# A change to a kernel

A Trainium2 kernel in Tile for eight cores. Each change is traced through the code before it is run; then its result is given, and at the end why.

## The inputs

From the reference program:

~~~python
kernel_name = 'mk_decoder_postln_d1_seqx_r8_f606eb'
~~~

The reference program's inputs, by name, type and shape, before any split over the cores:

~~~text
x: bfloat16 [1, 1024, 128]
ctx_1024: bfloat16 [1, 6404, 128]
L0_attn_qkv_w: bfloat16 [128, 384]
L0_attn_qkv_b: bfloat16 [384]
L0_attn_proj_w: bfloat16 [128, 128]
L0_attn_proj_b: bfloat16 [128]
L0_ffn_gate_w: bfloat16 [8, 128]
L0_ffn_w13_weight: bfloat16 [8, 512, 128]
L0_ffn_w2_weight: bfloat16 [8, 128, 256]
~~~

## The kernel

This version passes the check below.

~~~python
from contextlib import ExitStack
import concourse.bass as bass
from concourse import mybir
from concourse.masks import make_identity
F32 = mybir.dt.float32
F32R = mybir.dt.float32r
F16 = mybir.dt.float16
BF16 = mybir.dt.bfloat16
AF = mybir.ActivationFunctionType
ALU = mybir.AluOpType
AX = mybir.AxisListType
ET = mybir.EngineType
PSUM = bass.MemoryType.PSUM
N = 1024
F = 6404
FM = 6400
NCH = 51
E = 8
SCALE = 8.0 ** -0.5
BETA = 0.89
DEN_LO = 1e-3
DEN_HI = 1e8
def input_shard_spec():
    return {}
def kernel(tc, ins, outs):
    nc = tc.nc
    x, ctx = ins["x"], ins["ctx_1024"]
    out = outs[0]
    with (
        tc.tile_pool(name="const", bufs=1) as cp,
        tc.tile_pool(name="work", bufs=1) as wp,
        tc.tile_pool(name="pp", bufs=3) as pp,
        tc.tile_pool(name="gp", bufs=5) as gp,
        tc.tile_pool(name="po", bufs=2, space=PSUM) as po,
        tc.tile_pool(name="pm", bufs=2, space=PSUM) as pm,
        tc.manual_schedule(engines={ET.PE, ET.Activation, ET.DVE, ET.Pool}),
        ExitStack() as es,
    ):
        ps_cm = tc.tile_pool(name="ps", bufs=2, space=PSUM)
        ps = ps_cm.__enter__()
        def mtile(shape, dt=F32, name="m"):
            return pm.tile(shape, dt, name=name, tag="m")
        pid = nc.vector.partition_id()
        xT = cp.tile([128, 1, N], BF16, name="xT")
        nc.sync.dma_start_transpose(out=xT[:], in_=x[0])
        wqkv = cp.tile([128, 384], BF16, name="wqkv")
        nc.scalar.dma_start(out=wqkv[:], in_=ins["L0_attn_qkv_w"][:, :])
        bq = cp.tile([1, 384], BF16, name="bq")
        nc.scalar.dma_start(out=bq[:], in_=ins["L0_attn_qkv_b"][:].unsqueeze(0))
        wpj = cp.tile([128, 128], BF16, name="wpj")
        bp = cp.tile([1, 128], BF16, name="bp")
        bvc = cp.tile([128, 1], BF16, name="bvc")
        rt = cp.tile([128, 4, 9], F32, name="rt")
        gw = cp.tile([128, 8], BF16, name="gw")
        ctxT = cp.tile([128, 1, NCH * 128], BF16, name="ctxT")
        ctxb = cp.tile([128, NCH, 128], BF16, name="ctxb")
        w13T = cp.tile([128, 1, E * 512], BF16, name="w13T")
        w2T = cp.tile([128, 2, E * 128], BF16, name="w2T")
        nc.sync.dma_start_transpose(out=ctxT[:, :, 0:FM], in_=ctx[0, 0:FM])
        nc.sync.dma_start(out=wpj[:], in_=ins["L0_attn_proj_w"][:, :])
        nc.sync.dma_start(out=bp[:], in_=ins["L0_attn_proj_b"][:].unsqueeze(0))
        nc.sync.dma_start(out=bvc[:], in_=ins["L0_attn_qkv_b"][256:384].unsqueeze(1))
        for k in range(5):
            nc.sync.dma_start(
                out=ctxb[:, 10 * k:10 * k + 10, :],
                in_=ctx[0, 1280 * k:1280 * (k + 1)].rearrange("(c p) h -> p c h", p=128),
            )
        idf = cp.tile([128, 128], F32, name="idf")
        make_identity(nc, idf[:])
        tiny = cp.tile([1, 2], F32, name="tiny")
        nc.vector.memset(tiny, 0.0)
        warm = cp.tile([128, 256], BF16, name="warm")
        nc.vector.memset(warm[:], 0.0)
        v3 = wp.tile([128, 8, 16, 32], BF16, name="v3")
        nc.gpsimd.memset(v3[:, :, :, 16:32], 1.0)
        nc.scalar.activation(tiny[:, 0:1], tiny[:, 1:2], AF.Exp)
        wt = ps.tile([128, 2, 512], F32, name="wt", tag="s")
        for k in range(13):
            nc.tensor.matmul(wt[:, 0, 0:256], lhsT=warm[:, 0:128], rhs=warm[:, 0:256], start=True, stop=True)
        dirs = cp.tile([128, 2, 8], F32, name="dirs")
        dtmp = [dirs[:, 0], cp.tile([128, 8], F32, name="dt0")[:], cp.tile([128, 8], F32, name="dt1")[:], dirs[:, 1]]
        nc.vector.tensor_reduce(out=dirs[:, 0], in_=idf[:].rearrange("p (g d) -> p d g", d=8), axis=AX.X, op=ALU.add)
        g16 = cp.tile([128, 16], F32, name="g16")
        nc.vector.tensor_reduce(out=g16[:], in_=idf[:].rearrange("p (g d) -> p g d", d=8), axis=AX.X, op=ALU.add)
        for b in range(3):
            a = dtmp[b].rearrange("p (x s y) -> p x s y", s=2, y=1 << b)
            r = dtmp[b + 1].rearrange("p (x s y) -> p x s y", s=2, y=1 << b)
            nc.gpsimd.tensor_add(r[:, :, 0], a[:, :, 0], a[:, :, 1])
            nc.gpsimd.tensor_sub(r[:, :, 1], a[:, :, 0], a[:, :, 1])
        nc.gpsimd.tensor_scalar(dirs[:, 1], dirs[:, 1], 8.0 ** -0.5, None, ALU.mult)
        hb = cp.tile([128, 2, 4, 16], F32, name="hb")
        g4 = g16[:].rearrange("p (t l i) -> p t l i", t=2, l=2)
        dflat = dirs[:].rearrange("p s m -> p (s m)")
        for t in range(2):
            nc.gpsimd.tensor_mul(hb[:, t], dflat.unsqueeze(1).to_broadcast([128, 4, 16]),
                                 g4[:, t, 0, :].unsqueeze(2).to_broadcast([128, 4, 16]))
        lmk = cp.tile([128, 1], F32, name="lmk")
        nc.vector.tensor_reduce(out=lmk[:], in_=g4[:, :, 1, :], axis=AX.XY, op=ALU.add)
        m4 = cp.tile([128, 4], F32, name="m4")
        nc.vector.tensor_reduce(out=m4[:], in_=g4.rearrange("p t l i -> p i t l"), axis=AX.XY, op=ALU.add)
        nml = cp.tile([128, 1], F32, name="nml")
        nc.vector.tensor_scalar_mul(nml[:], lmk[:], -1.0)
        m0 = cp.tile([128, 1], F32, name="m0")
        nc.vector.tensor_scalar(m0[:], lmk[:], -1.0, 1.0, ALU.mult, ALU.add)
        g8 = cp.tile([128, 8], F32, name="g8")
        nc.vector.tensor_reduce(out=g8[:], in_=idf[:].rearrange("p (g m) -> p g m", m=16), axis=AX.X, op=ALU.add)
        bc = cp.tile([128, 2, 2, 4, 8], BF16, name="bc")
        nc.vector.memset(bc[:], 0.0)
        nc.vector.tensor_scalar_mul(bc[:, :, 1, :, 0], g8[:].rearrange("p (t i) -> p t i", t=2), -BETA / 128.0)
        m4f = cp.tile([128, 4, 128], BF16, name="m4f")
        nc.vector.tensor_copy(m4f[:], m4[:].unsqueeze(2).to_broadcast([128, 4, 128]))
        ones = cp.tile([128, 128], BF16, name="ones")
        nc.vector.memset(ones[:], 1.0)
        wq0 = cp.tile([128, 4, 2, 32], BF16, name="wq0")
        nc.vector.memset(wq0[:, :, 1, :], 0.0)
        bq0 = cp.tile([128, 4, 2, 32], BF16, name="bq0")
        nc.vector.memset(bq0[:], 0.0)
        bq2 = cp.tile([128, 4, 2, 32], BF16, name="bq2")
        nc.vector.memset(bq2[:], 0.0)
        ni0 = cp.tile([128, 128], BF16, name="ni0")
        nc.vector.tensor_scalar(ni0[:], idf[:], m0[:], -1.0, ALU.mult, ALU.mult)
        wk2 = cp.tile([128, 4, 2, 32], BF16, name="wk2")
        wq2 = cp.tile([128, 4, 2, 32], BF16, name="wq2")
        wq_v = wqkv[:, 0:128].rearrange("p (a c) -> p a c", a=4)
        wk_v = wqkv[:, 128:256].rearrange("p (a c) -> p a c", a=4)
        bq_v = bq[:, 0:128].rearrange("p (a c) -> p a c", a=4)
        for l in range(2):
            nc.vector.tensor_copy(wk2[:, :, l, :], wk_v)
            nc.vector.tensor_copy(wq2[:, :, l, :], wq_v)
            nc.scalar.copy(bq2[0:1, :, l, :], bq_v)
        nc.scalar.copy(bq0[0:1, :, 0, :], bq_v)
        def fl(t):
            return t[:].rearrange("p (u t) l c -> p u (t l c)", u=2)
        wk2f, wq2f, wq0f, bq2f, bq0f = fl(wk2), fl(wq2), fl(wq0), fl(bq2), fl(bq0)
        xo = cp.tile([128, 128], BF16, name="xo")
        nc.vector.tensor_copy(xo[:], xT[:, 0, :].rearrange("p (t r) -> p t r", r=8)[:, :, bass.ds(pid, 1)].rearrange("p t r -> p (t r)"))
        nc.vector.tensor_copy(wq0[:, :, 0, :], wq_v)
        onef = cp.tile([128, 128], F32, name="onef")
        mhalf = cp.tile([128, 1], F32, name="mhalf")
        idb = cp.tile([128, 128], BF16, name="idb")
        def late_constants():
            nc.gpsimd.memset(ctxb[:, 50, :], 0.0)
            nc.gpsimd.memset(ctxT[:, 0, FM:], 0.0)
            nc.gpsimd.memset(mhalf[:], -0.5)
            nc.gpsimd.memset(onef[:], 1.0)
            nc.gpsimd.tensor_copy(idb[:], idf[:])
            id4 = idf[:].rearrange("p (i r) -> p i r", r=32)
            nc.gpsimd.tensor_add(rt[:, :, 0:8], id4[:, :, 0:8], id4[:, :, 8:16])
            nc.gpsimd.tensor_copy(rt[:, :, 8], id4[:, :, 16])
            nc.sync.dma_start(out=ctxb[0:4, 50, :], in_=ctx[0, FM:F])
            with nc.allow_non_contiguous_dma(reason="four columns"):
                nc.sync.dma_start(out=ctxT[:, 0, FM:F], in_=ctx[0, FM:F].rearrange("a b -> b a"))
                nc.sync.dma_start(out=gw[:], in_=ins["L0_ffn_gate_w"][:, :].rearrange("e h -> h e"))
            nc.sync.dma_start_transpose(out=w13T[:], in_=ins["L0_ffn_w13_weight"].rearrange("e i h -> (e i) h"))
            nc.sync.dma_start_transpose(out=w2T[:], in_=ins["L0_ffn_w2_weight"].rearrange("e h i -> (e h) i"))
        kk = wp.tile([128, 2, N], BF16, name="kk")
        kk2 = wp.tile([128, 2, N], BF16, name="kk2")
        qq1 = wp.tile([128, 2, 4, 128], BF16, name="qq1")
        qq2 = wp.tile([128, 2, 4, 128], BF16, name="qq2")
        qh = [wp.tile([128, 128], BF16, name=f"qh{u}") for u in range(2)]
        aq = [wp.tile([128, 128], BF16, name=f"aq{u}") for u in range(2)]
        wc = [wp.tile([128, 128], BF16, name=f"wc{u}") for u in range(2)]
        ma = [wp.tile([128, 1], F32, name=f"ma{u}") for u in range(2)]
        bcf = bc[:].rearrange("p t l i d -> p (t l i d)")
        hbf = hb[:].rearrange("p t i m -> p (t i m)")
        def kproj_mm(u, lo, hi):
            kp = mtile([128, hi - lo], name="kp")
            nc.tensor.matmul(kp[:], lhsT=wk2f[:, u, :], rhs=xT[:, 0, lo:hi], start=True, stop=True)
            return kp
        def khigh(kp, n, eng):
            kh = pp.tile([128, 512], BF16, name="kh")
            if eng is nc.scalar:
                nc.scalar.copy(kh[:, 0:n], kp)
            else:
                nc.vector.tensor_copy(kh[:, 0:n], kp)
            return kh
        def ksplit(u, lo, hi, kp, kh):
            n = hi - lo
            nc.vector.scalar_tensor_tensor(
                out=kk[:, u, lo:hi], in0=kh[:, 0:n], scalar=nml[:], in1=kp, op0=ALU.mult, op1=ALU.add)
            nc.gpsimd.tensor_scalar(kk2[:, u, lo:hi], kh[:, 0:n], m0[:], lmk[:], ALU.mult, ALU.add)
        def kproj(u, lo, hi):
            kp = kproj_mm(u, lo, hi)
            ksplit(u, lo, hi, kp[:], khigh(kp[:], hi - lo, nc.vector))
        def kscale(u, kp):
            nc.vector.tensor_reduce(out=ma[u][:], in_=kp, axis=AX.X, op=ALU.add, apply_absolute_value=True)
        def kweigh(u):
            nc.vector.tensor_scalar(wc[u][:], hbf, ma[u][:], None, ALU.mult)
        def vproj_mm(b, pool):
            vp = pool.tile([128, 4, 128], F32, name="vp", tag="o" if pool is po else "m")
            for k in range(4):
                c = 4 * b + k
                nc.tensor.matmul(vp[:, k, :], lhsT=xT[:, 0, 128 * c:128 * (c + 1)], rhs=wqkv[:, 256:384], start=True, stop=True)
            return vp
        def vsplit(b, vp):
            vv = vp[:].rearrange("p c (h d) -> p c h d", d=8)
            sl = slice(4 * b, 4 * b + 4)
            nc.vector.tensor_copy(v3[:, sl, :, 0:8], vv)
            nc.vector.tensor_sub(v3[:, sl, :, 8:16], vv, v3[:, sl, :, 0:8])
        def qproj(u, pq):
            nc.tensor.matmul(pq, lhsT=wq2f[:, u, :], rhs=xo[:], start=True, stop=False)
            nc.tensor.matmul(pq, lhsT=bq2f[:, u, :], rhs=ones[:], start=False, stop=True)
            return pq
        def qsize(u, pool):
            hq = pool.tile([128, 128], F32, name="hq", tag="o" if pool is po else "m")
            nc.tensor.matmul(hq[:], lhsT=wc[u][:], rhs=qh[u][:], start=True, stop=True)
            nc.scalar.activation(aq[u][:], hq[:], AF.Abs)
        def zmat(u, pool):
            z = pool.tile([128, 128], F32, name="z", tag="o" if pool is po else "m")
            nc.tensor.matmul(z[:], lhsT=wq0f[:, u, :], rhs=xo[:], start=True, stop=False)
            nc.tensor.matmul(z[:], lhsT=bq0f[:, u, :], rhs=ones[:], start=False, stop=False)
            nc.tensor.matmul(z[:], lhsT=ni0[:], rhs=qh[u][:], start=False, stop=False)
            nc.tensor.matmul(z[:], lhsT=bcf, rhs=aq[u][:], start=False, stop=True)
            return z
        def expand(dst, src, u):
            nc.vector.tensor_mul(dst[:, u], src[u][:].unsqueeze(1).to_broadcast([128, 4, 128]), m4f[:])
        def spread(u, z):
            nc.vector.tensor_mul(qq2[:, u], z[:].unsqueeze(1).to_broadcast([128, 4, 128]), m4f[:])
        def S_half(s, u, c, w):
            a, b = ((kk, qq1), (kk2, qq2))[w]
            for t in range(2):
                nc.tensor.matmul(
                    s[:, t, :], lhsT=a[64 * t:64 * t + 64, u, 128 * c:128 * c + 128],
                    rhs=b[64 * t:64 * t + 64, u].rearrange("p i q -> p (i q)"),
                    start=(w == 0), stop=(w == 1))
        def S(u, c):
            s = ps.tile([128, 2, 512], F32, name="s", tag="s")
            S_half(s, u, c, 0)
            S_half(s, u, c, 1)
            return s
        def EXP(s):
            p = gp.tile([128, 2, 512], F16, name="p")
            nc.scalar.activation(p[:], s[:], AF.Exp, scale=SCALE)
            return p
        ops = [None, None]
        def EXP_halves(s):
            p = [wp.tile([128, 512], F16, name=f"plast{t}") for t in range(2)]
            for t in range(2):
                nc.scalar.activation(p[t][:], s[:, t, :], AF.Exp, scale=SCALE)
            return p
        def PV(u, c, p):
            if c == 0:
                if u == 0:
                    op = po.tile([128, 2, 128], F32, name="op", tag="o")
                    ops[u] = [op[:, 0, :], op[:, 1, :]]
                else:
                    ops[u] = [po.tile([128, 128], F32, name="op", tag="o")[:] for _ in range(2)]
            for t in range(2):
                for i in range(4):
                    nc.tensor.matmul(
                        ops[u][t][32 * i:32 * i + 32, :], lhsT=v3[:, c, 8 * u + 4 * t + i, :],
                        rhs=(p[t][:, 128 * i:128 * i + 128] if isinstance(p, list) else p[:, t, 128 * i:128 * i + 128]),
                        start=(c == 0 and (t == 0 or u == 1)), stop=(c == 7 and (t == 1 or u == 1)), skip_group_check=True)
        o = wp.tile([128, 128], F32, name="o")
        safe = wp.tile([128, 16], F32, name="safe")
        raws, tps = {}, {}
        def raw_copy(u):
            raws[u] = [wp.tile([128, 128], F32, name=f"raw{u}{t}") for t in range(2)]
            nc.vector.tensor_copy(raws[u][0][:], ops[u][0])
            if u == 0:
                nc.vector.tensor_copy(raws[u][1][:], ops[u][1])
            else:
                nc.scalar.copy(raws[u][1][:], ops[u][1])
        def raw_turn(u):
            tps[u] = mtile([128, 8, 9], name="tp")
            for t in range(2):
                nc.tensor.matmul(tps[u][:, 4 * t:4 * t + 4, :], lhsT=raws[u][t][:], rhs=rt[:].rearrange("p i d -> p (i d)"),
                                 start=True, stop=True)
        def epilogue(u):
            tp = tps[u]
            rd = wp.tile([128, 8], F32, name=f"rd{u}")
            nc.vector.reciprocal(rd[:], tp[:, :, 8])
            nc.vector.tensor_mul(o[:, 64 * u:64 * u + 64].rearrange("p (h d) -> p h d", d=8), tp[:, :, 0:8],
                                 rd[:].unsqueeze(2).to_broadcast([128, 8, 8]))
        dn = wp.tile([128, 16], F32, name="dn")
        dc = wp.tile([128, 16], F32, name="dc")
        def clamp():
            nc.vector.tensor_copy(dn[:, 8:16], tps[1][:, :, 8])
            nc.vector.tensor_scalar(dc[:], dn[:], DEN_LO, DEN_HI, ALU.max, ALU.min)
        def compare():
            nc.vector.tensor_tensor(safe[:], dc[:], dn[:], ALU.is_equal)
        spool = [ps, 1024]
        def warm_up(n):
            wt = spool[0].tile([128, spool[1]], F32, name="wt", tag="s")
            for k in range(n):
                nc.tensor.matmul(wt[:, 0:256], lhsT=warm[:, 0:128], rhs=warm[:, 0:256], start=True, stop=True)
        kp0 = kproj_mm(0, 0, 128)
        pq0 = po.tile([128, 128], F32, name="pq0", tag="o")
        qproj(0, pq0[:])
        st = po.tile([128, 512], F32, name="st", tag="o")
        qproj(1, st[:, 128:256])
        nc.tensor.matmul(st[:, 256:384], lhsT=wk2f[:, 1, :], rhs=xT[:, 0, 0:128], start=True, stop=True)
        kscale(0, kp0[:])
        kweigh(0)
        kh0 = khigh(kp0[:], 128, nc.scalar)
        nc.scalar.copy(qh[0][:], pq0[:])
        kh1 = khigh(st[:, 256:384], 128, nc.scalar)
        nc.scalar.copy(qh[1][:], st[:, 128:256])
        ksplit(0, 0, 128, kp0[:], kh0)
        qsize(0, pm)
        z0 = zmat(0, po)
        expand(qq1, qh, 0)
        late_constants()
        kscale(1, st[:, 256:384])
        ksplit(1, 0, 128, st[:, 256:384], kh1)
        kweigh(1)
        qz0 = wp.tile([128, 128], BF16, name="qz0")
        nc.scalar.copy(qz0[:], z0[:])
        kp0b = kproj_mm(0, 128, 512)
        kp0c = kproj_mm(0, 512, 1024)
        kh0 = khigh(kp0b[:], 384, nc.scalar)
        kh0c = khigh(kp0c[:], 512, nc.scalar)
        s_of, p_of = {}, {}
        s_of[0] = ps.tile([128, 2, 512], F32, name="s", tag="s")
        S_half(s_of[0], 0, 0, 0)
        qsize(1, po)
        expand(qq2, [qz0], 0)
        S_half(s_of[0], 0, 0, 1)
        ksplit(0, 128, 512, kp0b[:], kh0)
        vp0 = vproj_mm(0, po)
        s_of[1] = S(0, 1)
        ksplit(0, 512, 1024, kp0c[:], kh0c)
        vsplit(0, vp0)
        cs = wp.tile([128, 8], F32, name="cs")
        nc.vector.memset(cs[:], 0.0)
        cj = wp.tile([128, 1280], F32, name="cj")
        def cmax(k, lo, hi):
            nc.vector.tensor_reduce(out=cs[:, k:k + 1], in_=ctxT[:, 0, lo:hi], axis=AX.X, op=ALU.max, apply_absolute_value=True)
        def csquare():
            nc.gpsimd.tensor_mul(cj[:], ctxT[:, 0, 5120:6400], ctxT[:, 0, 5120:6400])
            nc.gpsimd.tensor_add(cj[:, 0:640], cj[:, 0:640], cj[:, 640:1280])
            nc.gpsimd.tensor_add(cj[:, 0:320], cj[:, 0:320], cj[:, 320:640])
        def cbound():
            nc.vector.tensor_reduce(out=cs[:, 5:6], in_=cj[:, 0:320], axis=AX.X, op=ALU.add)
            nc.vector.tensor_reduce(out=cs[:, 6:7], in_=cs[:, 0:5], axis=AX.X, op=ALU.max)
            nc.vector.scalar_tensor_tensor(out=cs[:, 7:8], in0=cs[:, 6:7], scalar=cs[:, 6:7], in1=cs[:, 5:6],
                                           op0=ALU.mult, op1=ALU.add)
        z1 = []
        def k1q():
            expand(qq1, qh, 1)
            spread(1, z1[0])
        def v1():
            vp1 = vproj_mm(1, pm)
            vf = wp.tile([128, 4, 128], F32, name="vf")
            nc.vector.tensor_copy(vf[:], vp1[:])
            vv = vf[:].rearrange("p c (h d) -> p c h d", d=8)
            nc.gpsimd.tensor_copy(v3[:, 4:8, :, 0:8], vv)
            nc.gpsimd.tensor_sub(v3[:, 4:8, :, 8:16], vv, v3[:, 4:8, :, 0:8])
        units = [(u, c) for u in range(2) for c in range(8)]
        side = {
            0: lambda: z1.append(zmat(1, pm)),
            1: lambda: v1(),
            2: lambda: k1q(),
            3: lambda: (kproj(1, 128, 512), kproj(1, 512, 1024)),
            5: lambda: (csquare(), cmax(0, 0, 1280)),
            9: lambda: (raw_copy(0), cmax(1, 1280, 2560)),
            10: lambda: cmax(2, 2560, 3840),
            12: lambda: cmax(3, 3840, 5120),
            13: lambda: (cmax(4, FM, F), cbound()),
        }
        for n in range(16):
            p_of[n] = EXP(s_of[n]) if n < 15 else EXP_halves(s_of[n])
            if n + 1 >= 2 and n + 1 < 16:
                s_of[n + 1] = S(*units[n + 1])
            if n >= 2:
                PV(*units[n - 2], p_of[n - 2])
            if n in side:
                side[n]()
        PV(*units[14], p_of[14])
        wpf = wp.tile([128, 128], F32, name="wpf")
        nc.gpsimd.tensor_copy(wpf[:], wpj[:])
        bvb = wp.tile([128, 128], BF16, name="bvb")
        nc.gpsimd.tensor_copy(bvb[:], bvc[:].to_broadcast([128, 128]))
        gwf = wp.tile([128, 8], F32, name="gwf")
        nc.gpsimd.tensor_copy(gwf[:], gw[:])
        warm_up(4)
        PV(*units[15], p_of[15])
        raw_turn(0)
        raw_copy(1)
        epilogue(0)
        nc.vector.tensor_copy(dn[:, 0:8], tps[0][:, :, 8])
        nc.scalar.activation(tiny[:, 0:1], tiny[:, 1:2], AF.Gelu_apprx_tanh)
        raw_turn(1)
        y = ps.tile([128, 2, 512], F32, name="y", tag="s")[:, 0, 0:128]
        nc.tensor.matmul(y, lhsT=xo[:], rhs=idb[:], start=True, stop=False)
        nc.tensor.matmul(y, lhsT=bvb[:], rhs=wpj[:], start=False, stop=False)
        nc.tensor.matmul(y, lhsT=ones[0:1, :], rhs=bp[:], start=False, stop=False)
        warm_up(3)
        epilogue(1)
        clamp()
        oT = mtile([128, 128], name="oT")
        nc.tensor.transpose(oT[:], o[:], idf[:])
        warm_up(2)
        oh = wp.tile([128, 128], BF16, name="oh")
        ol = wp.tile([128, 128], BF16, name="ol")
        oTs = wp.tile([128, 128], F32, name="oTs")
        nc.vector.tensor_copy(oTs[:], oT[:])
        compare()
        nc.tensor.matmul(y, lhsT=oTs[:], rhs=wpf[:], start=False, stop=True)
        nsafe = mtile([1, 16], name="nsafe")
        nc.tensor.matmul(nsafe[:], lhsT=onef[:, 0:1], rhs=safe[:], start=True, stop=True)
        nsum = wp.tile([1, 1], F32, name="nsum")
        unsafe = wp.tile([1, 1], mybir.dt.int32, name="unsafe")
        count = [
            lambda: nc.vector.tensor_reduce(out=nsum[:], in_=nsafe[:], axis=AX.X, op=ALU.add),
            lambda: nc.vector.tensor_scalar(unsafe[:], nsum[:], -1.0, 2048.0, ALU.mult, ALU.add),
        ]
        ca = mtile([128, 1], name="ca")
        nc.tensor.matmul(ca[:], lhsT=onef[:], rhs=cs[:, 7:8], start=True, stop=True)
        warm_up(8)
        ps_cm.__exit__(None, None, None)
        px = es.enter_context(tc.tile_pool(name="px", bufs=4, space=PSUM))
        spool[:] = [px, 512]
        def lnstats(src, xc, rs, eps=1e-5, between=(lambda: None,) * 2):
            st = pp.tile([128, 6], F32, name="st")
            nc.vector.bn_stats(st[:], src)
            between[0]()
            mv = pp.tile([128, 2], F32, name="mv")
            nc.vector.bn_aggr(mv[:], st[:])
            between[1]()
            ve = pp.tile([128, 1], F32, name="ve")
            nc.vector.tensor_scalar_add(ve[:], mv[:, 1:2], eps)
            nc.gpsimd.tensor_tensor(rs[:], ve[:], mhalf[:], ALU.pow)
            nc.vector.tensor_scalar_sub(xc[:], src, mv[:, 0:1])
        def layernorm(src, dst, eps=1e-5):
            xc = pp.tile([128, 128], F32, name="xc")
            rs = pp.tile([128, 1], F32, name="rs")
            lnstats(src, xc, rs, eps)
            nc.vector.tensor_scalar_mul(dst, xc[:], rs[:])
        al = wp.tile([128, 1], F32, name="al")
        ea = wp.tile([128, 1], F32, name="ea")
        dal = wp.tile([128, 128], F32, name="dal")
        def hscale():
            ci = wp.tile([128, 1], F32, name="ci")
            nc.vector.tensor_scalar_max(ci[:], ca[:], 1e-30)
            nc.vector.reciprocal(ci[:], ci[:])
            nc.vector.tensor_scalar(al[:], ci[:], 450.0, 1.0, ALU.mult, ALU.min)
            nc.vector.tensor_scalar_mul(dal[:], idf[:], al[:])
            nc.vector.tensor_scalar(ea[:], al[:], al[:], 1e-5, ALU.mult, ALU.mult)
        x1 = wp.tile([128, 128], F32, name="x1")
        xc1 = wp.tile([128, 128], F32, name="xc1")
        rs1 = wp.tile([128, 1], F32, name="rs1")
        lnstats(y, xc1, rs1, between=count)
        flag = nc.values_load(
            unsafe[0:1, 0:1], engines=(ET.PE, ET.Activation, ET.DVE, ET.Pool, ET.SP), min_val=0, max_val=2048,
            skip_runtime_bounds_check_because="2048 minus a count of at most 2048 ones")
        with tc.If(flag != 0, preferred_fallthrough_block=False):
            v3h = v3[:].rearrange("p c (u t i) e -> p c u t i e", u=2, t=2)
            oh6 = o[:].rearrange("p (u t i d) -> p u t i d", u=2, t=2, i=4)
            with tc.For_i(0, 2) as u, tc.For_i(0, 4) as i:
                du, di = bass.ds(u, 1), bass.ds(i, 1)
                qx = gp.tile([128, 2, 128], BF16, name="qx")
                kx = gp.tile([128, 2, N], BF16, name="kx")
                vx = gp.tile([128, 8, 2, 32], BF16, name="vx")
                on = gp.tile([128, 2, 8], F32, name="on")
                for w, (ka, qa) in enumerate(((kk, qq1), (kk2, qq2))):
                    nc.vector.tensor_copy(qx[:, w, :], qa[:, du, di, :].rearrange("p u i q -> p (u i q)"))
                    nc.vector.tensor_copy(kx[:, w, :], ka[:, du, :].rearrange("p u k -> p (u k)"))
                for t in range(2):
                    nc.vector.tensor_copy(vx[:, :, t, :], v3h[:, :, du, t, di, :].rearrange("p c u i e -> p c (u i e)"))
                for t in range(2):
                    rows = slice(64 * t, 64 * t + 64)
                    sx = [px.tile([128, 512], F32, name="sx", tag="s") for _ in range(2)]
                    for b in range(2):
                        for w in range(2):
                            nc.tensor.matmul(sx[b][:], lhsT=qx[rows, w, :], rhs=kx[rows, w, 512 * b:512 * b + 512],
                                             start=(w == 0), stop=(w == 1))
                    mx = pp.tile([128, 4], F32, name="mx")
                    for b in range(2):
                        nc.vector.tensor_reduce(out=mx[:, b:b + 1], in_=sx[b][:], axis=AX.X, op=ALU.max)
                    nc.vector.tensor_max(mx[:, 2:3], mx[:, 0:1], mx[:, 1:2])
                    nc.vector.tensor_scalar_mul(mx[:, 3:4], mx[:, 2:3], -SCALE)
                    pr = gp.tile([128, 2, 512], F32, name="pr")
                    pt = gp.tile([128, 2, 512], F16, name="pt")
                    for b in range(2):
                        nc.scalar.activation(pr[:, b, :], sx[b][:], AF.Exp, bias=mx[:, 3:4], scale=SCALE)
                    for b in range(2):
                        tx = px.tile([128, 512], F32, name="tx", tag="s")
                        for k in range(4):
                            nc.tensor.transpose(tx[:, 128 * k:128 * k + 128], pr[:, b, 128 * k:128 * k + 128], idf[:])
                        nc.vector.tensor_copy(pt[:, b, :], tx[:])
                    ox = px.tile([128, 32], F32, name="ox", tag="s")
                    for c in range(8):
                        nc.tensor.matmul(ox[:], lhsT=pt[:, c // 4, 128 * (c % 4):128 * (c % 4) + 128],
                                         rhs=vx[:, c, t, :],
                                         start=(c == 0), stop=(c == 7))
                    rx = pp.tile([128, 1], F32, name="rx")
                    nc.vector.reciprocal(rx[:], ox[:, 16:17])
                    os = pp.tile([128, 8], F32, name="os")
                    nc.vector.tensor_reduce(out=os[:], in_=ox[:, 0:16].rearrange("p (s d) -> p d s", s=2), axis=AX.X, op=ALU.add)
                    nc.vector.tensor_scalar_mul(on[:, t, :], os[:], rx[:])
                nc.vector.tensor_copy(oh6[:, du, :, di, :].rearrange("p u t i d -> p (u t) (i d)"), on[:])
            yx = px.tile([128, 128], F32, name="yx", tag="s")
            oTx = px.tile([128, 128], F32, name="oTx", tag="s")
            nc.tensor.transpose(oTx[:], o[:], idf[:])
            nc.scalar.copy(oh[:], oTx[:])
            nc.vector.tensor_sub(ol[:], oTx[:], oh[:])
            for k, (a, b) in enumerate(((xo, idb), (bvb, wpj), (ones[0:1], bp), (oh, wpj), (ol, wpj))):
                nc.tensor.matmul(yx[:], lhsT=a[:], rhs=b[:], start=(k == 0), stop=(k == 4))
            lnstats(yx[:], xc1, rs1)
            nc.scalar.activation(tiny[:, 0:1], tiny[:, 1:2], AF.Gelu_apprx_tanh)
        nc.vector.tensor_scalar_mul(x1[:], xc1[:], rs1[:])
        x1T = mtile([128, 128], name="x1T")
        nc.tensor.transpose(x1T[:], x1[:], idf[:])
        xh = wp.tile([128, 128], F16, name="xh")
        warm_up(3)
        nc.scalar.copy(xh[:], x1T[:])
        hscale()
        acc = po.tile([128, 128], F32, name="acc", tag="o")
        sizes = [2] + [4] * 11 + [3, 2]
        starts = [sum(sizes[:k]) for k in range(len(sizes))]
        nu = len(sizes)
        def S2(k):
            n = sizes[k]
            s = px.tile([128, 4, 128], F32, name="s2", tag="s")
            for j in range(n):
                c = starts[k] + j
                nc.tensor.matmul(s[:, j, :], lhsT=ctxT[:, 0, 128 * c:128 * c + 128], rhs=xh[:], start=True, stop=True)
            return s
        shared = (5, 10)
        later = []
        def GH(k, s):
            n = sizes[k]
            if k in shared:
                g = wp.tile([128, 4, 128], F32, name=f"g{k}")
                h = wp.tile([128, 4, 128], F16, name=f"h{k}")
                sa = wp.tile([128, 4, 128], F32, name=f"sa{k}")
                nc.scalar.activation(g[:], s[:], AF.Gelu_apprx_tanh)
                def rest():
                    nc.scalar.activation(sa[:], s[:], AF.Copy, scale=al[:])
                    nc.gpsimd.tensor_mul(h[:], sa[:], g[:])
                later.append(rest)
                return h
            g = gp.tile([128, 4, 128], F32, name="g")
            nc.scalar.activation(g[:, 0:n], s[:, 0:n], AF.Gelu_apprx_tanh)
            h = gp.tile([128, 4, 128], F16, name="h")
            nc.vector.scalar_tensor_tensor(out=h[:, 0:n], in0=s[:, 0:n], scalar=al[:], in1=g[:, 0:n],
                                           op0=ALU.mult, op1=ALU.mult)
            while later:
                later.pop()()
            return h
        def AV(k, h, last):
            n = sizes[k]
            for j in range(n):
                c = starts[k] + j
                nc.tensor.matmul(acc[:], lhsT=h[:, j, :], rhs=ctxb[:, c, :], start=False, stop=(last and j == n - 1))
        av_at = {k: [] for k in range(nu + 5)}
        for k in range(nu):
            av_at[k + 4 if k not in shared else nu + 4 if k == shared[-1] else k + 7].append(k)
        hk = {}
        for k in range(nu + 5):
            if k < nu:
                hk[k] = GH(k, S2(k))
            if k == 3:
                nc.tensor.matmul(acc[:], lhsT=dal[:], rhs=x1[:], start=True, stop=False)
            for m in av_at[k]:
                AV(m, hk[m], m == shared[-1])
        nc.scalar.activation(tiny[:, 0:1], tiny[:, 1:2], AF.Silu)
        warm_up(12)
        x2 = wp.tile([128, 128], F32, name="x2")
        layernorm(acc[:], x2[:], ea[:])
        ev = wp.tile([128, 8, 128], BF16, name="ev")
        with tc.collective(replica_groups=[list(range(8))], shared_outs=[ev[:]], sems=1) as cc:
            (recv,) = cc.sems
            x2T = mtile([128, 128], name="x2T")
            nc.tensor.transpose(x2T[:], x2[:], idf[:])
            warm_up(2)
            x2b = wp.tile([128, 128], BF16, name="x2b")
            x2f = wp.tile([128, 128], F32, name="x2f")
            nc.scalar.copy(x2b[:], x2T[:])
            nc.vector.tensor_copy(x2f[:], x2T[:])
            gus, sis, acs, oes, tes = {}, {}, {}, {}, {}
            def GU(e):
                gus[e] = px.tile([128, 4, 128], F32, name="gu", tag="s")
                for j in range(4):
                    col = e * 512 + 128 * j
                    nc.tensor.matmul(gus[e][:, j, :], lhsT=w13T[:, 0, col:col + 128], rhs=x2b[:], start=True, stop=True)
            def SILU(e):
                sis[e] = gp.tile([128, 2, 128], F32, name="si")
                nc.scalar.activation(sis[e][:], gus[e][:, 0:2, :], AF.Silu)
            def MUL(e):
                acs[e] = gp.tile([128, 2, 128], BF16, name="ac")
                nc.vector.tensor_mul(acs[e][:], gus[e][:, 2:4, :], sis[e][:])
            def OE(e):
                for j in range(2):
                    nc.tensor.matmul(oes[e], lhsT=acs[e][:, j, :], rhs=w2T[:, j, 128 * e:128 * e + 128],
                                     start=(j == 0), stop=(j == 1))
            def SCL(e, eng):
                tes[e] = wp.tile([128, 128], BF16, name=f"te{e}")
                if eng is nc.scalar:
                    nc.scalar.activation(tes[e][:], oes[e], AF.Copy, scale=cw[:, e:e + 1])
                else:
                    nc.vector.tensor_scalar_mul(tes[e][:], oes[e], cw[:, e:e + 1])
            def SUM(e):
                nc.tensor.matmul(ym[:], lhsT=idb[:], rhs=tes[e][:], start=False, stop=(e == 7))
            GU(0)
            GU(1)
            lg = mtile([128, 8], name="lg")
            nc.tensor.matmul(lg[:], lhsT=x2f[:], rhs=gwf[:], start=True, stop=True)
            GU(2)
            GU(3)
            ym = mtile([128, 128], name="ym")
            nc.tensor.matmul(ym[:], lhsT=idf[:], rhs=x2[:], start=True, stop=False)
            oe0 = po.tile([128, 4, 128], F32, name="oe0", tag="o")
            oe4 = po.tile([128, 2, 128], F32, name="oe4", tag="o")
            for e in range(6):
                oes[e] = oe0[:, e] if e < 4 else oe4[:, e - 4]
            for e in range(4):
                SILU(e)
            lg3 = lg[:].rearrange("p (g e) -> p g e", e=2)
            lp = wp.tile([128, 4, 2], F32, name="lp")
            nc.vector.tensor_copy(lp[:], lg3)
            MUL(0)
            gm8 = wp.tile([128, 4, 2], F32, name="gm8")
            nc.vector.tensor_max(gm8[:], lp[:, :, 0:1].to_broadcast([128, 4, 2]), lp[:, :, 1:2].to_broadcast([128, 4, 2]))
            oes[7] = mtile([128, 128], name="oe7")[:]
            GU(4)
            OE(0)
            SILU(4)
            gt = wp.tile([128, 8], F32, name="gt")
            nc.vector.max(gt[:], gm8[:].rearrange("p g e -> p (g e)"))
            MUL(1)
            GU(5)
            OE(1)
            SILU(5)
            mk = wp.tile([128, 8], F32, name="mk")
            nc.vector.tensor_scalar(mk[:], gm8[:].rearrange("p g e -> p (g e)"), gt[:, 2:3], -1e30, ALU.is_lt, ALU.mult)
            lm = wp.tile([128, 8], F32, name="lm")
            nc.vector.tensor_add(lm[:], lp[:].rearrange("p g e -> p (g e)"), mk[:])
            MUL(2)
            t8 = wp.tile([128, 8], F32, name="t8")
            nc.vector.max(t8[:], lm[:])
            GU(6)
            OE(2)
            MUL(3)
            df = wp.tile([128, 1], F32, name="df")
            nc.vector.tensor_sub(df[:], t8[:, 0:1], t8[:, 1:2])
            th = wp.tile([128, 1], F32, name="th")
            nc.scalar.activation(th[:], df[:], AF.Tanh, scale=0.5)
            SILU(6)
            GU(7)
            OE(3)
            SILU(7)
            c2 = wp.tile([128, 8], F32, name="c2")
            nc.vector.tensor_scalar(c2[:], lm[:], t8[:, 1:2], None, ALU.is_ge)
            MUL(4)
            w2s = wp.tile([128, 1], F32, name="w2s")
            nc.vector.tensor_scalar(w2s[:], th[:], -0.5, 0.5, ALU.mult, ALU.add)
            c1 = wp.tile([128, 8], F32, name="c1")
            nc.vector.tensor_scalar(c1[:], lm[:], t8[:, 0:1], th[:], ALU.is_ge, ALU.mult)
            cw = wp.tile([128, 8], F32, name="cw")
            nc.vector.scalar_tensor_tensor(out=cw[:], in0=c2[:], scalar=w2s[:], in1=c1[:], op0=ALU.mult, op1=ALU.add)
            OE(4)
            oes[6] = px.tile([128, 128], F32, name="oe6", tag="s")[:]
            for e in range(5, 8):
                MUL(e)
                OE(e)
            for e in range(8):
                SCL(e, nc.scalar if e < 6 else nc.vector)
            for e in range(8):
                SUM(e)
            x3 = wp.tile([128, 128], BF16, name="x3")
            layernorm(ym[:], x3[:])
            cc.remote_dma_broadcast_einops(ev[:], x3[:], remote_sem=recv, repeat="R p f -> S p R f")
            cc.wait_inc(recv, 16, acquire=[ev[:]])
        nc.sync.dma_start(out=out[0].rearrange("(p r) f -> p r f", r=8), in_=ev[:])
~~~

## The check

Each version is built for the chip and then run in the instruction-level simulator with its race detector on. The run must end, and the outputs must be finite and agree with the reference within bounds. A version can fail by a data race, a semaphore race, a deadlock, NaN or inf, wrong values, a read of memory that it has not written, or a refusal by the build. The simulator fills memory that was never written with NaN and refuses most reads of bytes that still belong to an earlier tile. Tile gives a tile its slot at its first write; tiles of one tag take their slots in the order in which the code first writes them, while other ready work may be reordered; a deadlock over slots is found when the kernel is built.

## Change 1, to the kernel above

~~~diff
--- before.py
+++ after.py
@@ -418,9 +418,7 @@
             mv = pp.tile([128, 2], F32, name="mv")
             nc.vector.bn_aggr(mv[:], st[:])
             between[1]()
-            ve = pp.tile([128, 1], F32, name="ve")
-            nc.vector.tensor_scalar_add(ve[:], mv[:, 1:2], eps)
-            nc.gpsimd.tensor_tensor(rs[:], ve[:], mhalf[:], ALU.pow)
+            nc.gpsimd.tensor_scalar(rs[:], mv[:, 1:2], eps, -0.5, ALU.add, ALU.pow)
             nc.vector.tensor_scalar_sub(xc[:], src, mv[:, 0:1])
         def layernorm(src, dst, eps=1e-5):
             xc = pp.tile([128, 128], F32, name="xc")
~~~

### Trace

1. The diff has one hunk, in `lnstats`. It removes the tile `ve` (tag "ve" of `pp`, [128,1] fp32), the VectorE add that filled it, and the Pool `tensor_tensor(rs[:], ve[:], mhalf[:], ALU.pow)`. It adds one Pool `tensor_scalar(rs[:], mv[:, 1:2], eps, -0.5, ALU.add, ALU.pow)`. Buffers touched: `mv`, `rs`, `eps`, and `mhalf`, which loses its reader. No PSUM bank, loop or collective is altered.

2. Callers by hand. First: `lnstats(y, xc1, rs1, between=count)`, eps 1e-5. Second, inside `tc.If`: `lnstats(yx[:], xc1, rs1)`, eps 1e-5. Third: `layernorm(acc[:], x2[:], ea[:])`, eps an SBUF [128,1] fp32 tile. Fourth: `layernorm(ym[:], x3[:])`, eps 1e-5. So scalar one is an immediate three times and a pointer once; scalar two is always the immediate -0.5.

3. Is the arithmetic the same? Before: ve = var + eps, rs = ve ** (-0.5). After: (var + eps) ** (-0.5), provided op0 uses the first scalar and op1 the second. The kernel fixes that convention: `tensor_scalar(m0[:], lmk[:], -1.0, 1.0, ALU.mult, ALU.add)` means lmk * -1 + 1. The operand is not reversed, so the base is the variance sum and the exponent is -0.5. The value agrees up to rounding.

4. Does any base reach zero or go negative? `mv[:, 1:2]` is the variance column, as before, and eps is positive; `ea` is al*al*1e-5 with al from `ALU.mult, ALU.min` on a positive reciprocal. The base is the same number that the removed add produced, so no new NaN arises.

5. Operand legality on Pool. The Trainium skill states that GpSimd has no PSUM access. `mv` is from `pp`, `ea` and `rs1` from `wp`, `rs` from `pp`: all SBUF. `src`, which is PSUM, stays on VectorE in `bn_stats` and `tensor_scalar_sub`. Shapes are [128,1] in and out, fp32, with element offset 1 in `mv` giving 4-byte alignment.

6. Is the instruction form accepted on Pool? `nc.gpsimd.tensor_scalar(kk2..., m0[:], lmk[:], ALU.mult, ALU.add)` already runs there with two pointers, and the `dirs` line with an immediate. A pointer plus an immediate occurs on VectorE in `ni0`. `ALU.pow` already runs on Pool, in `tensor_tensor`. The exact combination, pow as op1 of a Pool `tensor_scalar`, is not printed elsewhere, and the Trainium skill does not say. No printed line refuses it; this remains the open risk.

7. Ordering. Previously Pool waited for VectorE's `ve`; now it must wait for `bn_aggr`'s write of `mv`. Both are tile accesses, so Tile records the read-after-write and makes the semaphore. `ea` is written on VectorE in `hscale()`, issued before the gelu loop, and the Pool read gets its own tracked dependency. `between[1]()` only touches `nsum` and `unsafe`, so it has no part in this.

8. Does the new Pool read of `mv` meet a write? After it, `tensor_scalar_sub(xc[:], src, mv[:, 0:1])` only reads `mv`. The tag "mv" has three slots and four traced calls; the fourth tile reuses the first slot after its release, which depends on all accessors, the Pool read included. That Pool read needs only `bn_aggr` of its own call, long before, so no cycle forms.

9. The removed wait: the `ve` add stood on VectorE between `bn_aggr` and the subtract. Does the subtract still see `mv` from `bn_aggr` on the same engine? The Trainium skill warns that same-engine read-after-write needs a semaphore, and the pipeline flush is no substitute. `mv[:, 0:1]` is a tracked read of a tracked write, so Tile supplies that wait without the add.

10. Consumers: `nc.vector.tensor_scalar_mul(x1[:], xc1[:], rs1[:])` and the one in `layernorm` read what Pool writes, exactly as before. In the If branch, `rs1` is rewritten by the same engine with Tile tracking. `mhalf` is still written by its memset and simply has no reader. Tag "ve" vanishes, so space shrinks.

11. Weighing: no fault was followed to a failure. The riskiest new access is Pool's read of `mv[:, 1:2]` straight after `nc.vector.bn_aggr(mv[:], st[:])`, closed by Tile's dependency on that tile; the residual doubt is a build refusal of pow in that form. The forecast is a pass.

Verdict before the run: it passes the check (chance of passing: 79 in 100).

### Result

The version was refused by the build.

~~~text
AssertionError: tensor_scalar on nc.gpsimd: op0=add and op1=pow must each be one of bypass, add, subtract, mult, max, min, is_equal, is_gt, is_ge, is_le, is_lt, the Pool engine's TENSOR_SCALAR op set (neuron-cc: NCC_IXCG966 "Instruction engine check failed (Pool)"; a bit-vector op pair is a Vector-engine-only form there, NCC_IBIR766). not_equal and the bit-vector ops run on nc.vector.tensor_scalar; divide, pow, mod and abs_max on neither engine's tensor_scalar
~~~

## Trying a fix

Step 6 left this form open; the build now refuses it. The message names a `tensor_scalar` on `nc.gpsimd` with op0=add and op1=pow. The only such line is the one that the change added in `lnstats`. Add is in the Pool set that the message lists; pow is not, and no engine's `tensor_scalar` takes it, so moving the line to VectorE would not help. The kernel before the change ran pow on Pool as a `tensor_tensor` with `mhalf`, which is still filled. A repair can supply pow in that form and keep the add on Pool, without `ve` and without the VectorE add. `rs` can hold the sum, as both instructions write [128,1] fp32. No other printed `tensor_scalar` uses pow, and all four layer-norm calls go through this line.

~~~diff
--- before.py
+++ after.py
@@ -419,5 +419,6 @@
             nc.vector.bn_aggr(mv[:], st[:])
             between[1]()
-            nc.gpsimd.tensor_scalar(rs[:], mv[:, 1:2], eps, -0.5, ALU.add, ALU.pow)
+            nc.gpsimd.tensor_scalar(rs[:], mv[:, 1:2], eps, None, ALU.add)
+            nc.gpsimd.tensor_tensor(rs[:], rs[:], mhalf[:], ALU.pow)
             nc.vector.tensor_scalar_sub(xc[:], src, mv[:, 0:1])
         def layernorm(src, dst, eps=1e-5):
~~~

Both forms are printed on Pool: `tensor_scalar` with one scalar and None on `dirs`, and pow as a `tensor_tensor` before the change. Pool now reads `rs` right after writing it, on the same partitions, and Tile tracks that pair; `cj` is already updated in place there. No tile is added. The pointer `ea` as the only Pool scalar is the small remaining risk, since `m0` and `lmk` are printed only as a pair. A pass is expected. Chance of passing: 95 in 100.

The patched version passed the check.

The run confirms that add and pow build as two Pool instructions and that the whole version passes; it was not run on a chip. The patch cures the fault for the check. It keeps the removal of `ve` and of the VectorE add, and gives up the single fused instruction, so `mhalf` is still read. "Printed only as a pair" holds on Pool alone: VectorE's `ni0` line takes `m0` with an immediate.

## Why change 1 failed

The rule comes from the message: an operation is allowed or refused per instruction and per engine, when the version is built. Before the change these lines kept within it, because VectorE did the addition and Pool took the power as a two-tensor operation, with the exponent -0.5 held in `mhalf`. The first call to reach the refused line is likely `lnstats(y, xc1, rs1, between=count)`; the message names no call.

On a chip. The build refuses this version, so no program exists and nothing reaches a chip.

The trace in hindsight. Step 6 found the right risk but did not weigh it. It noted that pow as op1 of a Pool `tensor_scalar` "is not printed elsewhere", added "No printed line refuses it" and left the point as the open risk; the forecast in step 11 then treated the absence of a rule as little risk. Step 6 also let `ALU.pow` in `tensor_tensor` count as support, although that is a different instruction with its own set of operations.

The printed code held a hint. The first kernel kept a whole tile, written by `nc.gpsimd.memset(mhalf[:], -0.5)`, only so that pow could have a tensor exponent. Its Pool `tensor_scalar` calls use only `ALU.mult` and `ALU.add`. That suggests the immediate form was unavailable, without proving it.

Step 11 named the read of `mv[:, 1:2]` as the riskiest access and left the build refusal as residual doubt; the ranking should have been the reverse. The patched version keeps that Pool read and passed. Steps 3, 4 and 7 to 10, on arithmetic and ordering, could not decide the result of a version that was never built.

To carry over. When two instructions are fused into one `tensor_scalar`, check each ALU operation against that instruction's own allowed set on the engine that runs it; `pow` accepted in a Pool `tensor_tensor` does not make it legal in `tensor_scalar`, on Pool or on VectorE.
